# A change to a kernel

A Trainium2 kernel in raw Bass. Each change is traced through the code before it is run; then its result is given, and at the end why.

## The inputs

From the reference program:

~~~python
kernel_name = 'mk_sandwich_d2_jaxref_r8_494bf6'
~~~

The reference program's inputs, by name, type and shape:

~~~text
L0_attn_video: float32 [8, 512, 128]
L0_attn_Wq: float32 [128, 128]
L0_attn_bq: float32 [128]
L0_attn_Wk: float32 [128, 128]
L0_attn_bk: float32 [128]
L0_attn_Wv: float32 [128, 128]
L0_attn_bv: float32 [128]
L0_attn_Wo: float32 [128, 128]
L0_attn_bo: float32 [128]
L0_attn_proj: float32 [32, 8]
L0_attn_W1: float32 [512, 128]
L0_attn_b1: float32 [512]
L0_attn_W2: float32 [128, 512]
L0_attn_b2: float32 [128]
L0_attn_g2: float32 [128]
L0_attn_be2: float32 [128]
L0_attn_g3: float32 [128]
L0_attn_be3: float32 [128]
L0_ffn_in_proj_w: float32 [384, 128]
L0_ffn_in_proj_b: float32 [384]
L0_ffn_out_proj_w: float32 [128, 128]
L0_ffn_out_proj_b: float32 [128]
L0_ffn_gate_w: float32 [8, 128]
L0_ffn_gate_b: float32 [8]
L0_ffn_expert_w: float32 [8, 128, 128]
L0_ffn_expert_b: float32 [8, 128]
L0_ffn_ln1_w: float32 [128]
L0_ffn_ln1_b: float32 [128]
L0_ffn_ln2_w: float32 [128]
L0_ffn_ln2_b: float32 [128]
L1_attn_Wq: float32 [128, 128]
L1_attn_Wk: float32 [128, 128]
L1_attn_Wv: float32 [128, 128]
L1_attn_Wo: float32 [128, 128]
L1_attn_We: float32 [16, 128]
L1_ffn_gate_W: float32 [8, 128]
L1_ffn_w1_e: float32 [8, 128, 512]
L1_ffn_w3_e: float32 [8, 128, 512]
L1_ffn_w2_e: float32 [8, 512, 128]
L1_ffn_w1_s: float32 [8, 128, 64]
L1_ffn_w3_s: float32 [8, 128, 64]
L1_ffn_w2_s: float32 [8, 64, 128]
~~~

## The kernel

This version passes the check below. Parts that the changes do not touch are left out, as marked.

~~~python
from collections import namedtuple
from contextlib import ExitStack
import concourse.bass as bass
from concourse import mybir
F32 = mybir.dt.float32
F32R = mybir.dt.float32r
BF16 = mybir.dt.bfloat16
I32, U32 = mybir.dt.int32, mybir.dt.uint32
ALU = mybir.AluOpType
ACT = mybir.ActivationFunctionType
AXX = mybir.AxisListType.X
RMAX = bass.bass_isa.ReduceOp.max
B, S, D = 8, 512, 128
# ... lines 14 to 54 left out
    for L in range(n + 1):
# ... lines 56 to 85 left out
def performer_layer(nc, X, Y, ident, w, consts, padded, room, front, later_loads):
    ctx = ExitStack()
    with ctx:
# ... lines 89 to 140 left out
        within = lambda b: 0 <= b < B
        rounds = range(-2, B)
        L, M1, M2, M3 = B - 1, B - 2, B - 3, B - 4
# ... lines 144 to 188 left out
        def _(pe):
# ... lines 190 to 293 left out
            def turn_x1(e):
                dst = claim("x1T", e)
                pe.wait_ge(x1_ready, e + 1)
                transposed(dst, lambda t: x1[:, t, :], x1T_ps)
            def widen(e):
                pe.wait_ge(x1T_ready, e + 1)
                for c in range(FC):
                    if e + 2 < B:
                        pe.wait_ge(kx_used, (e + 2) * T + c + 1)
                    elif c == FOR_W2:
                        pe.wait_ge(r2_ready, e)
                    elif c == FOR_CM:
                        pe.wait_ge(cm_ready, B)
                    elif c == FOR_NUM:
                        pe.wait_ge(oT_ready, B)
                    nc.tensor.matmul(held[c][:], tile(w1, c), x1T[:], start=True, stop=True).then_inc(h_ps, 1)
            def narrow(e):
                dst = held[FOR_W2]
                pe.wait_ge(h_ready, e * FC + FC)
                for t in range(T):
                    for c in range(FC):
                        last = nc.tensor.matmul(tile(dst, t), hT[c][:, t * P:(t + 1) * P], w2[:, c, :], start=c == 0, stop=c == FC - 1)
                last.then_inc(w2_ps, 1)
            behind = front.on_tensor(pe)
            for b in rounds:
                m, f, a, e = b, b + 1, b - 1, b - 2
                if within(e):
                    turn_x1(e)
                if within(f):
                    turn_input(f)
                if within(m):
                    key_features(m, 0)
                    key_features(m, 1)
                if within(f):
                    project(f, "q")
                if within(m):
                    key_features(m, 2)
                    key_features(m, 3)
                if within(a):
                    output(a)
                if within(m):
                    turn_maxima(m)
                if within(f):
                    project(f, "k")
                if within(m):
                    spread_maxima(m)
                    query_features(m, 0)
                    query_features(m, 1)
                if within(f):
                    project_values(f)
                if within(e):
                    widen(e)
                if within(m):
                    query_features(m, 2)
                    query_features(m, 3)
                if within(f):
                    lengths(f)
                if within(m):
                    contexts(m)
                if within(f):
                    turn_lengths(f)
                if within(m):
                    turn_queries(m)
                    turn_contexts(m)
                    attend(m)
                if within(e):
                    narrow(e)
            turn_x1(M1)
            assert place["wo", L, 0][1] % RB == 1
            pe.wait_ge(qx_used, B * T)
            pe.wait_ge(front.loaded, front.n_loads)
            behind.turn_tokens(0)
            output(L)
            widen(M1)
            pe.wait_ge(r_ready, B)
            behind.turn_rotated(0)
            narrow(M1)
            behind.project(0, 0)
            turn_x1(L)
            behind.project(0, 1)
# ... lines 374 to 381 stand in the diff
            for n in range(GH * T):
                behind.score(0, 0, n // T, n % T)
        @block.gpsimd
        def _(pool):
            ch = Chain(pool, pool_steps, 0, None)
            ch.start(0)
            def inverse_root(k, c):
                pool.wait_ge(var_ready[k], c + 1)
                nc.gpsimd.tensor_tensor(rstd[k][:, c], mv[k][:, c, :, 1], half[:], ALU.pow).then_inc(rstd_ready[k], 1)
            def squares(f):
                if f:
                    pool.wait_ge(dg_ps, f)
                for k, (dst, src) in enumerate(((sqq, qT), (sqk, kT))):
                    pool.wait_ge(qk_ready, 2 * f + k + 1)
                    nc.gpsimd.tensor_tensor(dst[:], src[f % 2][:], src[f % 2][:], ALU.mult).then_inc(sq_ready, 1)
            def with_bias(c):
                if c == 0:
                    pool.wait_ge(loaded, 16 * len(loads))
                pool.wait_ge(y_ready, c + 1)
                if c >= 4:
                    pool.wait_ge(r_ready, c - 3)
                nc.gpsimd.tensor_tensor(yb[c % 4][:], y[:], bc(bo[:], T), ALU.add).then_inc(yb_ready, 1)
            def affine1(a):
                pool.wait_ge(n1_ready, a + 1)
                ch.do(nc.gpsimd.tensor_tensor(x1[:], x1[:], bc(g2[:], T), ALU.mult))
                ch.sync()
                nc.gpsimd.tensor_tensor(x1[:], x1[:], bc(be2[:], T), ALU.add).then_inc(x1_ready, 1)
                pool.wait_ge(x1_ready, a + 1)
                if a >= 2:
                    pool.wait_ge(r2_ready, a - 1)
                nc.gpsimd.tensor_tensor(x1b[a % 2][:], x1[:], bc(b2[:], T), ALU.add).then_inc(x1b_ready, 1)
            def affine2(g):
                pool.wait_ge(n2_ready, g + 1)
                ch.do(nc.gpsimd.tensor_tensor(second(g)[:], second(g)[:], bc(g3[:], T), ALU.mult))
                ch.sync()
                nc.gpsimd.tensor_tensor(second(g)[:], second(g)[:], bc(be3[:], T), ALU.add).then_inc(x2_ready, 1)
            nc.gpsimd.memset(half[:], -0.5).then_inc(half_ready, 1)
            nc.gpsimd.memset(feats[:], 0.0).then_inc(init, 1)
            ch.do(nc.gpsimd.memset(ones[:], 1.0))
            ch.do(nc.gpsimd.memset(unit[:], 1.0))
            ch.do(nc.gpsimd.memset(floor[:], EPS_K))
            ch.do(nc.gpsimd.memset(eps[:], EPS_K))
            ch.sync()
            pool.sem_inc(constants_ready, 1)
            pool.wait_ge(half_ready, 1)
            behind = front.on_pool(pool, ch)
            behind.set_half()
            for b in rounds:
                m, f, f2, a, g = b, b + 1, b + 2, b - 1, b - 3
                if within(g):
                    inverse_root(2, g)
                if within(f):
                    squares(f)
                if within(g):
                    affine2(g)
                if within(a):
                    inverse_root(1, a)
                if within(f2):
                    inverse_root(0, f2)
                if within(g):
                    inverse_root(3, g)
                if within(a):
                    affine1(a)
                if within(f2):
                    with_bias(f2)
                if 0 <= b < NG:
                    behind.clear_stacks(b)
                if b == NG:
                    pool.wait_ge(yb_ready, f2 + 1)
                    behind.guard_of_ones()
                if b == B - 2:
                    behind.inverse_root(0)
                    behind.inverse_root(1)
            pool.wait_ge(nd_ps, 2 * B)
            behind.turn(0, 0)
            inverse_root(1, L)
            inverse_root(2, M2)
            affine1(L)
# ... lines 460 to 470 stand in the diff
        @block.vector
        def _(dve):
            ch = Chain(dve, dve_steps, 0, None)
            ch.start(0)
            def spread(k, src):
                for t in range(T):
                    last = nc.vector.bn_stats(stats[k][:, t, :], src[:, t, :])
                ch.do(last)
            def moments(k, c):
                ch.sync()
                for t in range(T):
                    last = nc.vector.bn_aggr(mv[k][:, c, t, :], stats[k][:, t, :])
                ch.do(last)
                ch.sync()
                nc.vector.tensor_scalar_add(mv[k][:, c, :, 1], mv[k][:, c, :, 1], EPS).then_inc(var_ready[k], 1)
            def offsets(k, c):
                dve.wait_ge(rstd_ready[k], c + 1)
                nc.vector.scalar_tensor_tensor(nb[k][:, c], mv[k][:, c, :, 0], -1.0, rstd[k][:, c], ALU.mult, ALU.mult).then_inc(nb_ready[k], 1)
            def divide(a):
                dve.wait_ge(nd_ps, 2 * a + 2)
                nc.vector.reciprocal(rd[:], held[FOR_DEN][:]).then_inc(rd_ready, 1)
                dve.wait_ge(rd_ready, a + 1)
                if a:
                    dve.wait_ge(wo_ps, a)
                nc.vector.tensor_tensor(oT[:], held[FOR_NUM][:], rd[:], ALU.mult).then_inc(oT_ready, 1)
            def largest_keys(m):
                for t in range(T):
                    dve.wait_ge(kx_ps, m * T + t + 1)
                    last = nc.vector.tensor_reduce(kmx[:, t, :], feat(held[t][:]), AXX, ALU.max)
                ch.do(last)
                ch.sync()
                if m:
                    dve.wait_ge(kmT_ps, m)
                nc.vector.tensor_reduce(km[:], kmx[:].rearrange("p t h -> p h t"), AXX, ALU.max).then_inc(km_ready, 1)
            def largest_of_batch(m):
                dve.wait_ge(kmT_ps, m + 1)
                nc.vector.tensor_reduce(row[:], bank("km", m)[0:H, 0:P], AXX, ALU.max).then_inc(row_ready, 1)
                dve.wait_ge(row_ready, m + 1)
                if m:
                    dve.wait_ge(stab_ps, m)
                nc.vector.tensor_scalar(diag[:], ident[0:H, 0:H], row[:], None, ALU.mult).then_inc(spread_ready, 1)
            def shift_keys(m):
                dve.wait_ge(stab_ps, m + 1)
                dve.wait_ge(dg_ready, m + 1)
                nc.vector.tensor_tensor(ck[:], dg[m % 2][:, :, 32:32 + H], bc(bank("stab", m)[:, 0:H], T), ALU.add).then_inc(ck_ready, 1)
                dve.wait_ge(ck_ready, m + 1)
                for t in range(T):
                    if m and t == 0:
                        dve.wait_ge(cm_ps, m)
                    nc.vector.tensor_tensor(feat(kp[:, t, :]), feat(held[t][:]), each(ck[:, t, :], M), ALU.subtract).then_inc(kx_used, 1)
            def shift_queries(m, pair):
                for t in (2 * pair, 2 * pair + 1):
                    dve.wait_ge(qx_ps, m * T + t + 1)
                    last = nc.vector.tensor_reduce(qmx[:, t, :], feat(bank("qx", m, t)[:]), AXX, ALU.max)
                ch.do(last)
                ch.sync()
                dve.wait_ge(dg_ready, m + 1)
                ch.do(nc.vector.tensor_tensor(cq[:, both(pair)], qmx[:, both(pair)], dg[m % 2][:, both(pair), 0:H], ALU.add))
                ch.sync()
                for t in (2 * pair, 2 * pair + 1):
                    if m and t == 0:
                        dve.wait_ge(qpT_ps, m * T)
                    nc.vector.tensor_tensor(feat(qp[:, t, :]), feat(bank("qx", m, t)[:]), each(cq[:, t, :], M), ALU.subtract).then_inc(qx_used, 1)
            def mask_contexts(m):
                dve.wait_ge(cm_ps, m + 1)
                if m == 0:
                    dve.wait_ge(loaded, 16 * len(loads))
                else:
                    dve.wait_ge(cx_ps, m)
                src = held[FOR_CM]
                ch.do(nc.vector.scalar_tensor_tensor(cm[:, 1, :], src[:, P:2 * P], EPS_K * S, bmask[:], ALU.add, ALU.mult))
                ch.do(nc.vector.tensor_tensor(vm[:], src[:, 0:P], bmask[:], ALU.mult))
                ch.sync()
                nc.vector.scalar_tensor_tensor(cm[:, 0, :], cm[:, 1, :], bv[:], vm[:], ALU.mult, ALU.add).then_inc(cm_ready, 1)
            def with_input(a):
                dve.wait_ge(wo_ps, a + 1)
                dve.wait_ge(yb_ready, a + 1)
                if a:
                    dve.wait_ge(n1_ready, a)
                nc.vector.tensor_tensor(r[:], by_token(bank("wo", a)), yb[a % 4][:], ALU.add).then_inc(r_ready, 1)
# ... lines 551 to 562 left out
            behind = front.on_vector(dve, ch)
            for b in rounds:
                m, f2, a, g = b, b + 2, b - 1, b - 3
                if b == -1:
                    dve.wait_ge(projected, 16 * H)
                    nc.vector.tensor_scalar_mul(feats[:], feats[:], DH ** -0.25).then_inc(feats_ready, 1)
                if within(a):
                    divide(a)
                if within(g):
                    with_x1(g)
                if within(m):
                    largest_keys(m)
                if within(g):
                    spread(2, r2)
                if within(m):
                    largest_of_batch(m)
                if within(g):
                    moments(2, g)
                if within(a):
                    with_input(a)
                if within(b - 4):
                    residual(b - 4)
                if within(m):
                    shift_keys(m)
                if within(g):
                    offsets(2, g)
                if within(m):
                    shift_queries(m, 0)
                if within(a):
                    spread(1, r)
                if within(m):
                    shift_queries(m, 1)
                if within(a):
                    moments(1, a)
                if within(f2):
                    if f2 == LANES:
                        dve.wait_ge(x_loaded, 16)
                    spread(0, X[:, f2 * T:(f2 + 1) * T, :])
                if within(a):
                    offsets(1, a)
                if within(f2):
                    moments(0, f2)
                if within(g):
                    dve.wait_ge(x2_ready, g + 1)
                    spread(3, x2)
                if within(f2):
                    offsets(0, f2)
                if within(m):
                    mask_contexts(m)
                if within(g):
                    moments(3, g)
                    offsets(3, g)
                if b == B - 2:
                    for c in range(2):
                        dve.wait_ge(done, c + 1)
                        for k in range(3):
                            behind.moments(c, k)
                if b == B - 1:
                    behind.offsets(0)
                    behind.offsets(1)
                    behind.cast_masks()
            def spread2(g):
                dve.wait_ge(x2_ready, g + 1)
                spread(3, second(g))
            divide(L)
            with_x1(M2)
            with_input(L)
            spread(1, r)
            spread(2, r2)
            moments(1, L)
            moments(2, M2)
            behind.rotate(0)
            offsets(1, L)
            residual(M3)
            offsets(2, M2)
            with_x1(M1)
            spread(2, r2)
            moments(2, M1)
            spread2(M2)
            moments(3, M2)
# ... lines 643 to 650 stand in the diff
            spread2(M1)
            moments(2, L)
            moments(3, M1)
            offsets(2, L)
            offsets(3, M1)
            behind.keep_values(1)
            for n in range(GH * T // 2):
                behind.largest(0, 0, n // T, n % T)
            spread2(L)
            moments(3, L)
            residual(M1)
            offsets(3, L)
            for n in range(GH * T // 2, GH * T):
                behind.largest(0, 0, n // T, n % T)
            residual(L)
            for step in range(4):
                behind.cut_guard(0, 0, step)
        @block.scalar
        def _(act):
            def normalise(k, c, dst, src, signal):
                act.wait_ge(nb_ready[k], c + 1)
                for t in range(T):
                    last = nc.scalar.activation(dst[:, t, :], src[:, t, :], ACT.Identity, scale=rstd[k][:, c, t:t + 1], bias=nb[k][:, c, t:t + 1])
                last.then_inc(signal, 1)
            def input_norm(c):
                if c:
                    act.wait_ge(yT_ps, c)
                    act.wait_ge(yb_ready, c)
                normalise(0, c, y, X[:, c * T:(c + 1) * T, :], y_ready)
            def keep_input(f):
                act.wait_ge(yT_ps, f + 1)
                if f:
                    act.wait_ge(v_ps, f)
                nc.scalar.activation(yT[:], bank("yT", f)[:], ACT.Copy).then_inc(yT_ready, 1)
            def keep_projected(f):
                if f == 0:
                    act.wait_ge(first_loaded, 16 * len(first_loads))
                if f >= 2:
                    act.wait_ge(kx_ps, (f - 1) * T)
                    act.wait_ge(qx_ps, (f - 1) * T)
                for k, (name, dst, bias) in enumerate((("q", qT, bq), ("k", kT, bk))):
                    act.wait_ge(qk_ps, 2 * f + k + 1)
                    nc.scalar.activation(dst[f % 2][:], bank(name, f)[:], ACT.Identity, bias=bias[:]).then_inc(qk_ready, 1)
                if f >= 2:
                    act.wait_ge(cm_ps, f - 1)
                act.wait_ge(v_ps, f + 1)
                nc.scalar.activation(v[f % 2][:], by_token(bank("v", f)), ACT.Copy).then_inc(v_ready, 1)
            def keep_lengths(f):
                act.wait_ge(dg_ps, f + 1)
                if f:
                    act.wait_ge(dgt_ps, f)
                nc.scalar.activation(dgT[:], bank("dg", f)[0:64, :], ACT.Copy, scale=0.5 * DH ** -0.5).then_inc(dgT_ready, 1)
            def place_lengths(f):
                act.wait_ge(dgt_ps, f + 1)
                if f >= 2:
                    act.wait_ge(kx_used, (f - 1) * T)
                    act.wait_ge(qx_used, (f - 1) * T)
                nc.scalar.activation(dg[f % 2][:], bank("dgt", f)[:, 0:T * 64].rearrange("p (t k) -> p t k", t=T), ACT.Copy).then_inc(dg_ready, 1)
            def key_exponents(m):
                for pair in range(2):
                    act.wait_ge(kx_used, m * T + 2 * pair + 2)
                    nc.scalar.activation(kp[:, both(pair)], kp[:, both(pair)], ACT.Exp).then_inc(ke_ready, 1)
            def query_exponents(m, pair):
                act.wait_ge(qx_used, m * T + 2 * pair + 2)
                nc.scalar.activation(qp[:, both(pair)], qp[:, both(pair)], ACT.Exp).then_inc(qe_ready, 1)
            def keep_queries(m):
                if m == 0:
                    act.wait_ge(constants_ready, 1)
                else:
                    act.wait_ge(nd_ps, 2 * m)
                for g in range(T):
                    act.wait_ge(qpT_ps, m * T + g + 1)
                    nc.scalar.activation(qpT[:, g, :], bank("qpT", m, g)[:], ACT.Identity, bias=eps[:]).then_inc(qpT_ready, 1)
            def keep_contexts(m):
                act.wait_ge(cx_ps, m + 1)
                nc.scalar.activation(cx[:], bank("cx", m)[:, 0:2 * P].rearrange("p (k m) -> p k m", k=2), ACT.Copy).then_inc(cx_ready, 1)
            def keep_x1(e):
                act.wait_ge(x1T_ps, e + 1)
                if e:
                    act.wait_ge(h_ps, e * FC)
# ... lines 731 to 802 left out
GH = 4
NG = H // GH
# ... lines 805 to 809 left out
PoolSteps = namedtuple("PoolSteps", "inverse_root turn halves_of halves_of_context set_half clear_stacks guard_of_ones")
VectorSteps = namedtuple("VectorSteps", "moments offsets rotate keep_values largest cut_guard cast_masks")
# ... lines 812 to 825 left out
def attention_layer(nc, X, Y, ident, w, consts, causal, held, room=None):
# ... lines 827 to 851 left out
    with ctx:
# ... lines 853 to 868 left out
        narrow = lambda ap: ap[:].rearrange("r g j s -> r (g j s)").bitcast(BF16)[:, 0:NG * GH * S].rearrange("r (g j s) -> r g j s", g=NG, j=GH)
        kst, qst = (narrow(ap) if causal else ap for ap in (held.kst, held.qst))
# ... lines 871 to 873 left out
        cut, cutT = sb("cut", [P, 2, GH * T], F32 if causal else F32R), sb("cutT", [P, 32], F32 if causal else F32R)
# ... lines 875 to 909 left out
        within = lambda b: 0 <= b < B
# ... lines 911 to 982 left out
        def on_pool(pool, ch):
            def inverse_root(c):
                pool.wait_ge(var_ready, c + 1)
                nc.gpsimd.tensor_tensor(rstd[:, c], mv[:, c, :, 1], half[:], ALU.pow).then_inc(rstd_ready, 1)
            def turn(c, k):
                if c == 0 and k == 0:
                    pool.wait_ge(loaded, 16 * len(loads))
                if k == 0:
                    pool.wait_ge(y_ready, c + 1)
                    if c:
                        pool.wait_ge(rot_ready, c)
                    pair = lambda ap: ap.rearrange("p t (k two) -> p (t k) two", two=2)
                    for m in range(2):
                        last = nc.gpsimd.tensor_tensor(pair(turned[:])[:, :, m], pair(tokens(c))[:, :, 1 - m], pair(sin[:])[:, :, m], ALU.mult)
                    last.then_inc(turned_ready, 1)
                if k == 1:
                    pool.wait_ge(rT_ps, c)
                    ch.do(nc.gpsimd.tensor_tensor(rot[:], tokens(c), cos[:], ALU.mult))
                if k == 2:
                    pool.wait_ge(turned_ready, c + 1)
                    ch.sync()
                    nc.gpsimd.tensor_tensor(rot[:], rot[:], turned[:], ALU.add).then_inc(rot_ready, 1)
# ... lines 1005 to 1037 left out
            return PoolSteps(inverse_root, turn, halves_of, halves_of_context, set_half, clear_stacks, guard_of_ones)
        def on_vector(dve, ch):
# ... lines 1040 to 1055 left out
            def rotate(c):
                if c == 0:
                    dve.wait_ge(loaded, 16 * len(loads))
                else:
                    dve.wait_ge(rT_ps, c)
                dve.wait_ge(y_ready, c + 1)
                ch.do(nc.vector.tensor_tensor(rot[:], tokens(c), cos[:], ALU.mult))
                ch.sync()
                dve.wait_ge(turned_ready, c + 1)
                nc.vector.tensor_tensor(rot[:], rot[:], turned[:], ALU.add).then_inc(rot_ready, 1)
# ... lines 1066 to 1116 left out
            return VectorSteps(moments, offsets, rotate, keep_values, largest, cut_guard, cast_masks)
# ... lines 1118 to 1272 left out
        def _(pool):
            ch = Chain(pool, pool_steps, 0, None)
            ch.start(0)
            inverse_root, turn, halves_of, halves_of_context, set_half, clear_stacks, guard_of_ones = on_pool(pool, ch)
# ... lines 1277 to 1329 left out
            for b in rounds:
                c, a = b + 2, b - 1
                for h in range(STEPS):
# ... lines 1333 to 1338 left out
                    if within(c) and c >= LEAD:
                        if h == EPS_STEP and c >= 2:
                            inverse_root(c)
                        if causal and TURN <= h < TURN + 3:
                            turn(c, h - TURN)
# ... lines 1344 to 1359 left out
        def _(dve):
            ch = Chain(dve, dve_steps, 0, None)
            ch.start(0)
            moments, offsets, rotate, keep_values, largest, cut_guard, cast_masks = on_vector(dve, ch)
# ... lines 1364 to 1475 left out
                            keep_projected(c, 1)
                        if not causal and h == AT["c"]:
                            keep_context(c)
                        if not causal and h == AT["v"]:
                            keep_values(c)
                    if within(a):
                        for hf in range(2):
                            if h == AT[f"o{hf}"]:
                                keep_heads(a, hf)
                        if h == AT["oT"]:
                            keep_attended(a)
                        if not causal and h == AT["wo"]:
                            keep_output(a)
                        if h == NORM2:
                            normalise2(a)
                    if h in (7, 23):
                        to, tg = group(b, h // 8 - 1)
                        if within(to):
                            keep_out(to, tg // 2)
        @block.tensor
        def _(pe):
            vacated, turn_tokens, turn_rotated, project, project_values, project_context, score = on_tensor(pe)
            def turn_out(a, hf):
                pe.wait_ge(kept, a * 2 + hf + 1)
                vacated(f"o{hf}", a)
                for t in range(T):
                    last = nc.tensor.transpose(tile(bank(f"o{hf}", a), t), oe[:, hf, t * P:(t + 1) * P], ident[:])
                last.then_inc(o_ps, 1)
            def turn_back(a):
                pe.wait_ge(o_used, a * 2 + 2)
                vacated("oT", a)
                for t in range(T):
                    last = nc.tensor.transpose(tile(bank("oT", a), t), o[:, t, :], ident[:])
                last.then_inc(oT_ps, 1)
            def project_out(a):
                if a == 0:
                    pe.wait_ge(out_loaded, 16 * len(out_loads))
                pe.wait_ge(oT_ready, a + 1)
                vacated("wo", a)
                for t in range(T):
                    last = nc.tensor.matmul(tile(bank("wo", a), t), tile(oT, t), wo[:], start=True, stop=True)
                last.then_inc(wo_ps, 1)
            def scores_by_key(b, g, j, u):
                n = b * H + g * GH + j
                if j == 0 and u == 0:
                    pe.wait_ge(m_loaded, (b * NG + g + 1) * 32)
                if n:
                    pe.wait_ge(p_ready, n * 2 + u - 1)
                elif u == 0:
                    pe.wait_ge(init, 1)
                for c in order[u]:
                    lo = place[c][1]
                    last = nc.tensor.matmul(st_bank[u][:, lo:lo + width[c]], kst[:, g, j, c * P:(c + 1) * P],
                                            qst[:, g, j, S - width[c]:S], start=True, stop=True)
                last.then_inc(st_ready, 1)
            def weigh_values(b, g, c):
                if c == 0:
                    if causal:
                        pe.wait_ge(masked, (b * NG + g + 1) * GH)
                    else:
                        pe.wait_ge(p_ready, (b * NG + g + 1) * GH * 2)
                    if g % 2 == 0:
                        pe.wait_ge(placed, b * 2 + g // 2 + 1)
                        if b * 2 + g // 2:
                            pe.wait_ge(kept, b * 2 + g // 2)
                s = g % 2
                for j in range(GH):
                    last = nc.tensor.matmul(o_bank[32 * j:32 * j + 32, S - width[c]:S], vaug[g // 2][:, s, c, j, :],
                                            prob(s, j)[:, at(c):at(c) + width[c]],
                                            start=s == 0 and c == 0, stop=s == 1 and c == T - 1)
                last.then_inc(pv_done, 1)
            for b in rounds:
                c, a = b + 2, b - 1
                for h in range(STEPS):
                    g, j, u = h // 8, h // 2 % GH, h % 2
                    ahead, behind = group(b, g + 2), group(b, g - 1)
                    if within(ahead[0]) and not lead(ahead):
                        score(*ahead, j, 2 * u)
                    now = keys_step(b, h)
                    if now:
# ... lines 1556 to 1563 stand in the diff
                            turn_tokens(c)
                        if causal and h == AT["rT"]:
                            turn_rotated(c)
                        if h == AT["q"]:
                            project(c, 0)
                        if h == AT["k"]:
                            project(c, 1)
                        if not causal and h == AT["c"]:
                            project_context(c)
                        if h == AT["v"]:
                            project_values(c)
                    if within(a):
                        for hf in range(2):
                            if h == AT[f"o{hf}"]:
                                turn_out(a, hf)
                        if h == AT["oT"]:
                            turn_back(a)
                        if h == AT["wo"]:
                            project_out(a)
def shift_logits(nc, ch, lg, red):
    ch.do(nc.vector.tensor_reduce(red[:, :, 0], lg[:], AXX, ALU.max))
    ch.sync()
    return nc.vector.tensor_tensor(lg[:], lg[:], each(red[:, :, 0], NE), ALU.subtract)
def normalise_gates(nc, ch, lg, red):
    ch.do(nc.vector.tensor_reduce(red[:, :, 1], lg[:], AXX, ALU.add))
    ch.sync()
    ch.do(nc.vector.reciprocal(red[:, :, 0], red[:, :, 1]))
    ch.sync()
    ch.do(nc.vector.tensor_tensor(lg[:], lg[:], each(red[:, :, 0], NE), ALU.mult))
    ch.sync()
def choose(nc, ch, k, probs, order, tmp, red, hot):
    left = probs if k == 0 else tmp
    ch.do(nc.vector.tensor_reduce(red[:, :, 0], left[:], AXX, ALU.max))
    ch.sync()
    ch.do(nc.vector.tensor_tensor(hot[:, k], left[:], each(red[:, :, 0], NE), ALU.is_equal))
    ch.sync()
    ch.do(nc.vector.tensor_tensor(hot[:, k], hot[:, k], bc(order[:], probs.shape[1]), ALU.mult))
    ch.sync()
    ch.do(nc.vector.tensor_reduce(red[:, :, 1], hot[:, k], AXX, ALU.max))
    ch.sync()
    ch.do(nc.vector.tensor_tensor(hot[:, k], hot[:, k], each(red[:, :, 1], NE), ALU.is_equal))
    ch.sync()
    if k == 0:
        ch.do(nc.vector.scalar_tensor_tensor(tmp[:], hot[:, 0], -2.0, probs[:], ALU.mult, ALU.add))
        ch.sync()
def keep_chosen(nc, ch, probs, hot, gates):
    ch.do(nc.vector.tensor_tensor(hot[:, 0], hot[:, 0], hot[:, 1], ALU.add))
    ch.sync()
    return nc.vector.tensor_tensor(gates[:, :, 0:NE], hot[:, 0], probs[:], ALU.mult)
GATING_STEPS = 1 + 3 + 6 + 5 + 1
def gate_tokens(nc, SRC, ident, w, consts, GATES, prefix, experts=None, halves=None, values=None):
    ctx = ExitStack()
    with ctx:
        sb = lambda name, shape, dt=F32: ctx.enter_context(nc.sbuf_tensor(prefix + name, shape, dt))
        sems = []
        lanes = range(WIDE)
        IT = B // WIDE
        def sem(name):
            sems.append(ctx.enter_context(nc.semaphore(prefix + name)))
            return sems[-1]
        sb2 = lambda name, shape, dt=F32: [sb(f"{name}{L}", shape, dt) for L in lanes]
        sem2 = lambda name: [sem(f"{name}{L}") for L in lanes]
        y_bank = [ctx.enter_context(nc.psum_tensor(f"{prefix}y_bank{L}", [P, 512], F32)) for L in lanes]
        small = [ctx.enter_context(nc.psum_tensor(f"{prefix}small{L}", [P, 512], F32)) for L in lanes]
        gw, order = sb("gw", [P, NE]), sb("order", [P, NE])
        loads = [(gw, w["gateT"]), (order, consts["order"])]
        FIRST = 2
        if halves is None:
            gb, eb = sb("gb", [P, NE]), sb("eb", [NE, D])
            loads += [(gb, w["gate_b"]), (eb, w["expert_b"])]
            gl, gT = sb2("gl", [P, T, NE]), sb2("gT", [NE, S])
        else:
            stage = [sb(f"stage{k}", [P, 3, 512]) for k in range(2)]
            high, low = experts
        y, yf = sb2("y", [P, T, D]), sb2("yf", [P, S])
        stats, mv, rstd = sb2("stats", [P, T, 6]), sb2("mv", [P, T, 2]), sb2("rstd", [P, T])
        half = sb("half", [P, T])
        if halves is None:
            lg, tmp = sb("lg", [P, B * T, NE]), sb("tmp", [P, B * T, NE])
            hot, red = sb("hot", [P, 2, B * T, NE]), sb("red", [P, B * T, 2])
# ... lines 1644 to 1788 left out
def mixture_layer(nc, X, Y, ident, weights, w, consts, front):
# ... lines 1790 to 1804 left out
    with ctx:
# ... lines 1806 to 1830 left out
        within = lambda b: 0 <= b < B
# ... lines 1832 to 1847 left out
        def _(pe):
            def turn(c):
                if c >= 2:
                    pe.wait_ge(xT_ready, c)
                for t in range(T):
                    last = nc.tensor.transpose(tile(turned(c), t), Y[:, c * T + t, :], ident[:])
                last.then_inc(xT_ps, 1)
# ... lines 1855 to 1893 left out
            turn(0)
            turn(1)
            logits(0)
            logits(1)
            for b in rounds:
                ahead = b % GB == 0 and b + GB < B
                for t in range(T):
# ... lines 1901 to 1907 left out
                    if ahead and t == 0:
                        turn(b + 2)
                    if ahead and t == 1:
                        logits(b + 2)
                        turn(b + 3)
# ... lines 1913 to 1915 left out
        def _(pool):
            ch = Chain(pool, pool_steps, 0, None)
            ch.start(0)
            def inverse_root(a):
                if a == 0:
                    pool.wait_ge(half_ready, 1)
                pool.wait_ge(var_ready, a + 1)
                nc.gpsimd.tensor_tensor(rstd[:, a], mv[:, a, :, 1], half[:], ALU.pow).then_inc(rstd_ready, 1)
# ... lines 1924 to 1947 left out
            for b in rounds:
# ... lines 1949 to 1952 left out
                if within(b - 1):
                    inverse_root(b - 1)
                if within(b - 2):
                    inverse_root2(b - 2)
                for c, first in enumerate(AHEAD):
                    if b == first:
                        next_layer.inverse_root(c)
# ... lines 1960 to 2186 left out
def routed_layer(nc, X, ident, w, consts, out, padded):
# ... lines 2188 to 2200 left out
    with ctx:
# ... lines 2202 to 2214 left out
        upper, before, same, ones = (sb(n, [P, P], BF16) for n in ("upper", "before", "same", "ones"))
# ... lines 2216 to 2298 left out
        def _(pe):
            def turn(b):
                pe.wait_ge(y_ready, b + 1)
                if b > EARLY:
                    pe.wait_ge(yT_ready, b)
                for t in range(T):
                    last = nc.tensor.transpose(tile(flips[b], t), rows[:, b * T + t, 0, 0:D], ident[:])
                last.then_inc(flip_ps, 1)
# ... lines 2307 to 2375 left out
            turn(0)
            turn(1)
            pe.wait_ge(first_loaded, 16 * len(first_loads))
            for b in range(EARLY):
                if b + 2 < EARLY:
                    turn(b + 2)
                score(b)
            for m in range(M + LAG):
# ... lines 2384 to 2388 left out
                if m == 0:
                    turn(EARLY)
                if m == RANKS:
                    ranks(0)
                if 2 <= m < 2 + EARLY - 1:
                    turn(EARLY + m - 1)
# ... lines 2395 to 2845 left out
~~~

## The check

Each version is built for the chip and then run in the instruction-level simulator with its race detector on. The run must end, and the outputs must be finite and agree with the reference within bounds. A version can fail by a data race, a semaphore race, a deadlock, NaN or inf, wrong values, a read of memory that it has not written, or a refusal by the build. The simulator fills memory that was never written with NaN and refuses most reads of bytes that still belong to an earlier tile. The race detector takes semaphore waits and drains, with what follows from them, as order. Queue order serves between TensorE's matmuls and transposes, except in the row-tile case below; on another engine it does not order a compute instruction's write after an earlier compute instruction's read, whatever the distance. It also counts as data races, when nothing orders them, two engines on one PSUM bank and 32-partition quadrant, reads included; two matmuls from different row tiles of one tiling mode into one bank and quadrant; and two Pool instructions in which different Q7 cores both read or both write the same 16 partitions, the cores being counted from each operand's start partition. A wait on an engine's compute instruction covers its earlier compute instructions. Most reads of SBUF or PSUM bytes last written under another tensor's name are refused, padding included.

## Change 1, to the kernel above

~~~diff
--- before.py
+++ after.py
@@ -374,8 +374,8 @@
             widen(L)
             behind.project_values(0)
             behind.turn_tokens(1)
+            narrow(L)
             behind.turn_rotated(1)
-            narrow(L)
             behind.project(1, 0)
             behind.project(1, 1)
             behind.project_values(1)
@@ -460,11 +460,11 @@
             affine2(M2)
             inverse_root(2, M1)
             inverse_root(3, M2)
+            behind.turn(1, 0)
             behind.halves_of(0, 0)
             behind.halves_of(0, 1)
-            behind.turn(1, 0)
+            inverse_root(2, L)
             affine2(M1)
-            inverse_root(2, L)
             inverse_root(3, M1)
             affine2(L)
             inverse_root(3, L)
@@ -643,8 +643,8 @@
             offsets(2, M1)
             offsets(3, M2)
             dve.wait_ge(sq_ready, 2 * B)
+            behind.rotate(1)
             behind.keep_values(0)
-            behind.rotate(1)
             residual(M2)
             with_x1(L)
             spread(2, r2)
@@ -1556,8 +1556,7 @@
                         scores_by_key(now[0], now[1] // 8, j, u)
                     if within(ahead[0]) and not lead(ahead):
                         score(*ahead, j, 2 * u + 1)
-                    if within(behind[0]) and u == 1 and j in (1, 3):
-                        weigh_values(*behind, j - 1)
+                    if within(behind[0]) and u == 1:
                         weigh_values(*behind, j)
                     if within(c) and c >= LEAD:
                         if h == AT["yT"]:
~~~

### Trace

1. The hunks in order.
 - Tensor tail of `performer_layer`: `narrow(L)` moves ahead of `behind.turn_rotated(1)`. It touches `held[FOR_W2]`, `hT`, `w2_ps`, `rT_ps`.
 - Pool tail: `behind.turn(1, 0)` moves ahead of `halves_of(0, 0)` and `halves_of(0, 1)`; `inverse_root(2, L)` moves ahead of `affine2(M1)`.
 - Vector tail: `behind.rotate(1)` moves ahead of `behind.keep_values(0)`. It touches `rot`, `rot_ready`, and the bank of projected values.
 - `attention_layer` tensor loop: `weigh_values` is issued at each u == 1 with index j, instead of in pairs (0,1) and (2,3) at j = 1 and 3.

2. Tensor tail. `narrow(L)` waits `h_ready >= L*FC+FC`, supplied by ScalarE after `widen(L)`, which is still earlier. `turn_rotated(1)` needs `rot_ready` to reach 2 and then writes a bank. Can `narrow(L)` need anything after `turn_rotated(1)`? Its `held[FOR_W2]` bank was last filled by `widen(L)`, whose outputs `h_ready` covers. ScalarE must produce `h_ready` for L without first waiting on `rT_ps` 2. In the old order `turn_rotated(1)` preceded `narrow(L)`, so ScalarE may have put `keep_rotated(1)` before the last h; its lines are omitted. If so, ScalarE would wait for `rT_ps` 2 while TensorE waited for `h_ready`: a cycle. The printed lines do not show it.

3. Pool tail, `turn(1, 0)`. It waits `y_ready >= 2` and `rot_ready >= 1`, then writes `turned` and increments `turned_ready` to 2. `rot_ready` 1 comes from `behind.rotate(0)`, which waits on `turned_ready` 1 from `behind.turn(0, 0)`, earlier in both orders. `rotate(0)` reads `turned` before that increment, so the overwrite is ordered. `y_ready` 2 comes from ScalarE after `offsets(1)`, issued at b == B-1 by VectorE. Neither needs the halves work. `halves_of(0, k)` follows immediately.

4. Pool, `inverse_root(2, L)`. It waits `var_ready[2] >= 8`, from VectorE's `moments(2, L)`. Now it precedes `affine2(M1)`, which increments `x2_ready` to 7. VectorE order: `rotate(1)`, `keep_values(0)`, `residual(M2)`, `with_x1(L)`, `spread(2, r2)`, then `spread2(M1)`, then `moments(2, L)`. `spread2(g)` is `dve.wait_ge(x2_ready, g + 1)`; for M1 = 6 that is `x2_ready >= 7`.
 Who supplies the seventh increment? Only `affine2`: in-loop g = b-3 reaches 4, giving 5; `affine2(M2)` gives 6; `affine2(M1)` gives 7. So VectorE stands at `x2_ready >= 7` before `moments(2, L)`, while Pool stands at `var_ready[2] >= 8` before `affine2(M1)`.

5. Could `var_ready[2]` reach 8 another way? `moments(k, c)` ends in `.then_inc(var_ready[k], 1)`. In the loop g runs 0..4, five increments; `moments(2, M2)` is the sixth, `moments(2, M1)` the seventh, `moments(2, L)` the eighth. No eighth comes earlier: the printed tail before `spread2(M1)` has only M2 and M1. Loop call `behind.moments` uses the next layer's own semaphore. Is it possible that `second(g)` for M1 is signalled elsewhere? `x2_ready` is incremented only in `affine2`, and a printed VectorE `spread2(M1)` necessarily waits for 7. Both queues issue in order, so the cycle closes on every schedule.

6. Vector tail, `rotate(1)` before `keep_values(0)`. It waits `rT_ps >= 1` from `turn_rotated(0)`, `y_ready >= 2`, `turned_ready >= 2`. `turned_ready` 2 now comes before Pool's halves work, so nothing there needs `keep_values(0)`. On TensorE, `turn_rotated(0)` precedes `project_values(0)`, and `turn_rotated(1)` waits for `rotate(1)`. This hunk closes on the printed order.

7. Attention loop. Old: j = 1 issued c = 0, 1 and j = 3 issued 2, 3. New: one at each j, order 0, 1, 2, 3 retained. Count of `pv_done` is unchanged. `weigh_values` c = 0 comes two steps sooner and waits `masked >= (b*NG+g+1)*GH` for the previous group's four heads, or `p_ready >= (b*NG+g+1)*GH*2`. At j = 0, u = 1 of the next group, `scores_by_key` has already waited `p_ready` n*2+u-1 = n*2, all eight of the preceding group. `masked` is produced from omitted lines; its relation to later work is not shown. `kept` for an earlier group pair is likewise omitted. The start flag remains on s == 0, c == 0.

8. Weighing. The hang in steps 4 and 5 rests wholly on printed lines: Pool holds `affine2(M1)` behind `inverse_root(2, L)`, VectorE holds `moments(2, L)` behind `spread2(M1)`. It is certain and independent of timing. The possible h cycle of step 2 would also be a hang. No race or wrong value is found that must be met earlier. The forecast is that the run stops in the performer tail with Pool and VectorE waiting on each other.

Verdict before the run: it deadlocks (chance of passing: 3 in 100).

### Result

The version deadlocked.

~~~text
DeadlockException: Deadlock detected!
simulate(): machine quiescent with 44 timeline(s) still parked — deadlock:
  core 0 I-1666: parked on SemWait { wait: SyncWait { sync_type: semaphore, id: 141, ant_name: Some("rope_qk_kept"), wait_mode: sem_ge_imm, wait_value: Some(3), wait_reg: None }, receive_overhead_ns: 29 }
  core 0 I-1971: parked on SemWait { wait: SyncWait { sync_type: semaphore, id: 177, ant_name: Some("pf_var_ready2"), wait_mode: sem_ge_imm, wait_value: Some(8), wait_reg: None }, receive_overhead_ns: 35 }
[cut]
~~~

## Trying a fix

Steps 4 and 5 found this: `pf_var_ready2` >= 8 is the wait of Pool's `inverse_root(2, L)`, placed by the change before `affine2(M1)`. The other line, `rope_qk_kept` >= 3, likely belongs to TensorE held up downstream. The message is cut there, so the other waits are unseen.

~~~diff
--- before.py
+++ after.py
@@ -464,6 +464,6 @@
             behind.halves_of(0, 0)
             behind.halves_of(0, 1)
+            affine2(M1)
             inverse_root(2, L)
-            affine2(M1)
             inverse_root(3, M1)
             affine2(L)
~~~

`affine2(M1)` gives the seventh `x2_ready`, so `spread2(M1)` and then `moments(2, L)` can run, and `var_ready[2]` reaches 8 before Pool needs it. No count or space changes. The rest of the change stays. The remaining risk is a fault hidden so far: `narrow(L)` against left-out ScalarE order, or the earlier `weigh_values` waiting for `masked` from left-out lines. Neither is shown by the printed code, so passing is more likely than not. Chance of passing: 77 in 100.

The patched version passed the check.

The run confirms that the version with `affine2(M1)` before `inverse_root(2, L)` passes in the simulator; it was not run on a chip. The patch cures the fault and gives up one move of the change. The passing run tested the remaining moves together, and no run tested any of them by itself. VectorE's `moments(2, L)` could instead go ahead of `spread2(M1)`, which would keep that move, untried. Placing `rope_qk_kept` on TensorE was a guess at left-out lines.

## Why change 1 failed

The rule comes from the code: each engine takes its own stream in order, so a wait cannot be met when its increment stands behind another engine's wait for a call that this wait holds back. Before the change, `affine2(M1)` stood ahead of `inverse_root(2, L)` and broke that circle. The Trainium skill's page on debugging hangs names an unsatisfiable set of semaphore waits as a cause of kernel hangs, so a chip would hang too (not run).

The trace in hindsight. Steps 4 and 5 decided it, and their counts of five, six, seven and eight hold on recounting with B = 8, M2 = 5, M1 = 6 and L = 7.

Step 2 rested on omitted ScalarE lines, and step 7 on omitted lines for `masked` and `kept`; its order of scores against values also depends on `keys_step`, which is not printed. The patched version keeps `narrow(L)` before `behind.turn_rotated(1)`, `behind.rotate(1)` before `behind.keep_values(0)`, and the new `weigh_values` placement. Its pass settles for the simulator that the cycle feared in step 2 does not exist and that the attention loop passes the check.

To carry over. When a wait is moved ahead of a producing call on one engine's queue, follow the awaited increment back through the other engine's program order and check that no earlier wait there needs the call just delayed, whether directly or through a further engine.
